# A change to a kernel

A Trainium2 kernel in raw Bass. Each change is traced through the code before it is run; then its result is given, and at the end why.

## The inputs

From the reference program:

~~~python
kernel_name = 'mk_gnn_ffn_d1_gnn_r16_15f1ed'
~~~

The reference program's inputs, by name, type and shape:

~~~text
x: float32 [3125, 256]
src: int32 [50000]
dst: int32 [50000]
L0_gnn_W: float32 [256, 2048]
L0_gnn_att_src: float32 [8, 256]
L0_gnn_att_dst: float32 [8, 256]
L0_gnn_bias: float32 [256]
L0_ffn_router_w: float32 [8, 256]
L0_ffn_w1: float32 [8, 256, 256]
L0_ffn_b1: float32 [8, 256]
L0_ffn_w2: float32 [8, 256, 256]
L0_ffn_b2: float32 [8, 256]
~~~

## The kernel

This version passes the check below. Parts that the changes do not touch are left out, as marked.

~~~python
from contextlib import ExitStack
import concourse.bass as bass
from concourse import mybir
F32 = mybir.dt.float32
I32 = mybir.dt.int32
U8 = mybir.dt.uint8
ALU = mybir.AluOpType
ACT = mybir.ActivationFunctionType
AX_X = mybir.AxisListType.X
PE, POOL = mybir.EngineType.PE, mybir.EngineType.Pool
P = 128
BIG = 1e30
# ... lines 13 to 17 left out
EXP_LOW = -87.0
LOG2E = 1.4426950408889634
ROUND = 12582912.0
EXP2_COEF = [1.53533621e-04, 1.33988746e-03, 9.61843736e-03, 5.55033247e-02, 2.40226479e-01, 6.93147203e-01]
CHUNKS = 16
BLK = 128
# ... lines 24 to 27 left out
HOME = 32
UNIT = 2
SPREAD = 20
OVER = SPREAD - UNIT
# ... lines 32 to 34 left out
TURN_BLOCKS = 4
# ... lines 36 to 46 left out
AGG_RING = 3
# ... lines 48 to 51 left out
def gat_moe_kernel(nc, x, src, dst, W, att_src, att_dst, gnn_bias, router_w, w1, b1, w2, b2, out):
# ... lines 53 to 56 left out
    TILES = -(-N // P)
    FULL = N // P
    LAST = N - FULL * P
    NB = -(-E // (BLK * 2 * QUAD)) * 2 * QUAD
    EP = NB * BLK
    TURN_ROWS = NB // TURN_BLOCKS
    RUN = TURN_BLOCKS * BLK
    TURN_LAST = E - (TURN_ROWS - 1) * RUN
    HOMES = P // HOME
    LAST_WHOLE = LAST // 16 * 16
    TURN_WHOLE = TURN_ROWS // 16 * 16
    NS = TILES * HOMES
    GB = CHUNKS * GROUP_KB
    ROOM = 2 * GB
    GROUPS = len(GROUP_PLAN)
    WHOLE = sum(kb == GROUP_KB for kb, _ in GROUP_PLAN)
# ... lines 73 to 78 left out
    PIECES = 2 * CHUNKS + 1
    assert TURN_BLOCKS * TURN_ROWS == NB and 0 < TURN_LAST <= RUN and TURN_ROWS <= P
    assert LOOK_UPS[-1][1] == TILES and H * CHUNKS == P and D == 2 * P and C == D and N < TILES * P
    assert first_of[GROUPS] == NB and LOOPED % 2 == 0 and LAST_BLOCKS % (2 * QUAD) == 0 and SLOT0 % QUAD == 0
    assert all(kb == GROUP_KB and ch == CHUNKS for kb, ch in GROUP_PLAN[:WHOLE])
    assert all(kb * ch == SHORT for kb, ch in GROUP_PLAN[WHOLE:-1]) and SHORT == SPREAD_RING * QUAD
    assert all((first_of[g] + SLOT0) % ROOM + first_of[g + 1] - first_of[g] <= ROOM for g in range(GROUPS - 2, GROUPS))
    assert SLOTS * H <= 512 and 2 * GB % (SPREAD_RING * QUAD) == 0 and TILES % UNROLL == 0 and NS % ACC_RING == 1
    BANK = 512 // (UNIT * H)
    MAX_PLACE = (ACC_RING - 1) * BANK + HOME // UNIT - 1
    assert MAX_PLACE < 128 and UNIT == 2 and BANK == 32 and NS < 128
# ... lines 90 to 102 left out
    assert FIRST_JOBS <= -(-(2 * (FIRST_TILES * P - P + LAST) - NX * (P - 1)) // P) and FIRST_TILES % UNROLL == 0 and FIRST_TILES <= TN_RING
    assert Y_RING == len(BASE_STORES) and BASE_STORES[-1][1] == TILES - UNROLL
# ... lines 105 to 107 left out
    assert N <= NOBODY
    slot_table = nc.dram_tensor("slot_table", [SLOT_ROWS + 2 * P, SLOT], F32).ap()
    MIRROR = TILES * P - 1
    with ExitStack() as ctx:
# ... lines 112 to 133 left out
        assert o <= RING
# ... lines 135 to 141 left out
        assert at_w1 + 4 * D <= at_W and at_raw0 + 2 * RAW <= at_x and at_agg0 + AGG <= RING
        assert at_x <= (first_of[WHOLE - 1] + SLOT0) % ROOM * ROW + GB * ROW
# ... lines 144 to 153 left out
        assert o <= at_x
# ... lines 155 to 162 left out
        assert o <= at_agg1
# ... lines 164 to 169 left out
        ahead_of = ring[0:1, o:o + N2 * len(FIVES) * NX].rearrange("p (j b) -> p j b", b=len(FIVES) * NX)
        o += N2 * len(FIVES) * NX
        assert o <= at_w1
        SCAN = GL + 5
        NSCAN = 11
        STAGE = HOME_COLS
        arena = sb("arena", [P, SPREAD_RING * QUAD * SPREAD * H + NSCAN * SCAN + ACC_RING * STAGE + NB * H])
        o = 0
        spread = arena[0:BLK, o:o + SPREAD_RING * QUAD * SPREAD * H].rearrange("p (q n) -> p q n", n=SPREAD * H)
        starts_in = arena[0:TURN_ROWS, o:o + RUN * H]
# ... lines 180 to 186 stand in the diff
        dst_keys = arena[0:TURN_ROWS, o:o + RUN].bitcast(I32)
        o += NSCAN * SCAN
        edges_i = arena[0:TURN_ROWS, o:o + 2 * RUN].bitcast(I32).rearrange("p (a n) -> p a n", a=2)
        edges_end = arena[TURN_ROWS // 32 * 32:TURN_ROWS, o:o + 2 * RUN].bitcast(I32)
        edges_f = arena[0:TURN_ROWS, o + 2 * RUN:o + 4 * RUN].rearrange("p (a n) -> p a n", a=2)
        assert 4 * RUN <= ACC_RING * STAGE
        stage = [arena[:, o + j * STAGE:o + (j + 1) * STAGE] for j in range(ACC_RING)]
        o += ACC_RING * STAGE
        score_d = arena[0:BLK, o:o + NB * H].rearrange("p (b h) -> p b h", h=H)
        home_f, first_f, even_f, slot_f, last_home_f, extra_f, row_f = (
# ... lines 197 to 200 left out
        assert 8 * NB <= NB * H
        assert RUN * H + 2 * NB <= SPREAD_RING * QUAD * SPREAD * H and RUN * H <= NSCAN * SCAN
# ... lines 203 to 217 left out
        assert o <= ARENA
        tT = [sb(f"tT{j}", [P, 2, P]) for j in range(2)]
        zero_rows = sb("zero_rows", [P, SLOT])
        start_rows = sb("start_rows", [TURN_ROWS, H])
        start_idx = sb("start_idx", [TURN_ROWS, 1], I32)
# ... lines 223 to 225 left out
        hot_room = sb("hot", [BLK, GB * SPREAD])
        hot = hot_room[:, :].rearrange("p (s d) -> p s d", d=SPREAD)
        same_node = hot_room[0:TURN_ROWS, 0:RUN]
# ... lines 229 to 232 left out
        ids = sb("ids", [P, HOME])
# ... lines 234 to 269 left out
        for n in (keep_cols, GL - BLK, SHORT * SPREAD, LAST_BLOCKS * SPREAD):
            spare.append(early[:, at:at + n])
            at += n
        assert at <= dead * H
        early_hot = [spare[n][0:BLK, :].rearrange("p (s d) -> p s d", d=SPREAD) for n in (2, 3)]
# ... lines 275 to 279 left out
        node_keys = sb("node_keys", [P, TILES])
        row_places = sb("row_places", [TURN_ROWS, 1], I32)
# ... lines 282 to 292 left out
        chunk_sel = sb("chunk_sel", [P, CHUNKS])
# ... lines 294 to 296 left out
        piece_in = sb("piece_in", [P, 6, CHUNKS])
# ... lines 298 to 304 left out
        piece_out = sb("piece_out", [P, 2, CHUNKS])
# ... lines 306 to 337 left out
        job_i = sb("job_i", [P, JOBS], I32)
        job_wait = sb("job_wait", [1, JOBS, CLOSE], I32)
        five_at = sb("five_at", [1, len(FIVES), NX])
        job_w = [sb(f"job_w{j}", [P, 2]) for j in range(3)]
        dest_wide = sb("dest_wide", [P, NX])
        banks = ctx.enter_context(nc.psum_tensor("banks", [P, 8, 512], F32))
        bank = [banks[:, j, :] for j in range(8)]
        xsT_bank = [bank[0], bank[3]]
        h_bank = [bank[1], bank[2]]
        y_bank = [bank[4], bank[5]]
        columns = banks[:, :, :].rearrange("p (k b) n -> p k (b n)", k=2)
# ... lines 349 to 354 stand in the diff
        in_edges, in_W, in_small = sem("in_edges"), sem("in_W"), sem("in_small")
        in_att = [sem(f"in_att{a}") for a in range(2)]
        edges_pad, keys_ready, dst_stored = sem("edges_pad"), sem("keys_ready"), sem("dst_stored")
        in_nodes = [sem(f"in_nodes{i}") for i in range(TILES // UNROLL)]
        in_proj_w, in_weights = sem("in_proj_w"), sem("in_weights")
        whole_done = sem("whole_done")
        dve_chain, pool_chain = sem("dve_chain"), sem("pool_chain")
        pool_mark = sem("pool_mark")
        consts_ready, moe_consts = sem("consts_ready"), sem("moe_consts")
        x_pad, node_pad = sem("x_pad"), sem("node_pad")
        edges_ready, edgesT_done, idx_ready = sem("edges_ready"), sem("edgesT_done"), sem("idx_ready")
        home_row_ready, home_bc_done, step_cols_ready, step_row_done, steps_ready = (
            sem("home_row_ready"), sem("home_bc_done"), sem("step_cols_ready"), sem("step_row_done"), sem("steps_ready"))
        blocks_counted = sem("blocks_counted")
# ... lines 369 to 379 left out
        filled_ready, score_dT_done, score_d_ready = sem("filled_ready"), sem("score_dT_done"), sem("score_d_ready")
# ... lines 381 to 386 left out
        alpha_scan, alphaT_done, alpha_ready, rescaled = (
            sem("alpha_scan"), sem("alphaT_done"), sem("alpha_ready"), sem("rescaled"))
# ... lines 389 to 418 left out
        def turned_bank(t):
            return bank[4 + t % 2] if t < TILES - UNROLL else bank[(7, 5)[t % 2]]
# ... lines 421 to 440 left out
        def blocks_of(g):
            return chunks_of(g) * kb_of(g)
        def got_of(g):
            return g % 2 if g < GROUPS - 2 else g - GROUPS + 4
        def got_by(g):
            return 16 * sum(blocks_of(i) for i in range(g + 1) if got_of(i) == got_of(g))
        block = ctx.enter_context(nc.Block())
        @block.sync
        def _(sp):
            for a, ends_of in ((1, dst), (0, src)):
                sp.dma_start(edges_i[0:TURN_WHOLE, a, :], ends_of[0:TURN_WHOLE * RUN].rearrange("(i n) -> i n", n=RUN))\
                    .then_inc(in_edges, 16)
            sp.wait_ge(edges_pad, 1)
            for a, ends_of in ((1, dst), (0, src)):
                for i in range(TURN_WHOLE, TURN_ROWS):
                    n = min(RUN, E - i * RUN)
                    sp.dma_start(edges_i[i:i + 1, a, 0:n], ends_of[i * RUN:i * RUN + n].rearrange("(i n) -> i n", i=1))\
# ... lines 458 to 466 left out
            sp.dma_start(starts_table[0:EP, :].rearrange("(i n) h -> i (n h)", n=RUN), starts_in)\
                .then_inc(starts_zeroed, 16)
            def load_scan(g):
# ... lines 470 to 475 left out
                line = dst_scan[g % 2]
                if g == 0:
                    sp.dma_start(line[0:H, 1:n + 2], bass.AP(tensor=dst_table.tensor, offset=0, ap=[[0, H], [1, n + 1]]))\
                        .then_inc(in_scan[g % 2], 16)
                    sp.dma_start(line[H:H * ch, 0:n + 2], bass.AP(tensor=dst_table.tensor, offset=n - 1, ap=[[n, ch - 1], [0, H], [1, n + 2]]))\
                        .then_inc(in_scan[g % 2], 16)
                elif g < GROUPS - 1:
                    sp.dma_start(line[0:H * ch, 0:n + 2], bass.AP(tensor=dst_table.tensor, offset=at - 1, ap=[[n, ch], [0, H], [1, n + 2]]))\
                        .then_inc(in_scan[g % 2], 16)
                else:
                    sp.dma_start(line[0:H * (ch - 1), 0:n + 2],
                                 bass.AP(tensor=dst_table.tensor, offset=at - 1, ap=[[n, ch - 1], [0, H], [1, n + 2]]))\
                        .then_inc(in_scan[g % 2], 16)
                    sp.dma_start(line[H * (ch - 1):H * ch, 0:n + 1], bass.AP(tensor=dst_table.tensor, offset=EP - n - 1, ap=[[0, H], [1, n + 1]]))\
# ... lines 490 to 504 left out
            sp.dma_start(starts_in, starts_table[0:EP, :].rearrange("(i n) h -> i (n h)", n=RUN))\
# ... lines 506 to 586 left out
        def _(pool):
            count = [0]
            def link(ins):
                count[0] += 1
                ins.then_inc(pool_chain, 1)
                pool.wait_ge(pool_chain, count[0])
# ... lines 593 to 599 left out
            pool.tensor_copy(ids[:, :], ids_i[:, :]).then_inc(consts_ready, 1)
            pool.wait_ge(consts_ready, 2)
            link(pool.tensor_scalar(node_keys[:, :], node_ids[:, :], -1.0, float(MIRROR), ALU.mult, ALU.add))
            link(pool.tensor_scalar(node_half[:, 0:TILES], node_keys[:, :], 0.5, None, ALU.subtract))
            pool.tensor_scalar(node_half[:, TILES:], node_keys[:, :], 0.5, None, ALU.add).then_inc(consts_ready, 1)
            link(pool.iota(row_places[:, :], pattern=[[0, 1]], base=TURN_ROWS - 1, channel_multiplier=-1))
# ... lines 606 to 615 left out
            pool.indirect_dma_start(dst_table.rearrange("(i n) -> i n", n=RUN), bass.IndirectOffsetOnAxis(row_places[:, 0:1], 0),
# ... lines 617 to 649 left out
            def far_blocks(g):
                pool.wait_ge(alpha_ready, g + 1)
                is_far = pool.value_load(far[0:1, g:g + 1], min_val=0, max_val=2 * NS)
                with pool.If(is_far > 0):
                    before_g = pool.value_load(far_before[0:1, g:g + 1], min_val=0, max_val=NB)
                    with pool.Fori(0, blocks_of(g) // 2) as s:
                        for j in range(2):
# ... lines 657 to 659 left out
                            pool.tensor_copy(far_rows[:, j, :].unsqueeze(1),
# ... lines 661 to 665 left out
                            with pool.If(more > 0):
                                with pool.Fori(0, more) as d:
# ... lines 668 to 670 left out
                                    to = pool.snap((at + d) % NS)
                                    pool.tensor_tensor(extra_rel[:, :], dst_far[:, bass.ds(b, 1)],
                                                       home_at[0:BLK, bass.ds(to, 1)], ALU.subtract)\
                                        .then_inc(extra_rel_ready, 1)
                                    pool.wait_ge(extra_rel_ready, n + 1)
                                    pool.tensor_tensor(extra_hot[:, 0, :], ids[0:BLK, :],
                                                       extra_rel[:, 0:1].to_broadcast([BLK, HOME]),
                                                       ALU.subtract).then_inc(extra_rel_ready2, 1)
# ... lines 679 to 683 left out
                                    pool.tensor_tensor(
                                        extra[:, bass.ds(n % 2, 1), :].rearrange("p o (d h) -> p o d h", h=H),
                                        extra_hot[:, :, :].unsqueeze(3).to_broadcast([BLK, 1, HOME, H]),
                                        alpha[:, bass.ds(b, 1), :].unsqueeze(2).to_broadcast([BLK, 1, HOME, H]),
# ... lines 688 to 706 left out
            for g in range(2, GROUPS - 1):
                far_blocks(g - 2)
                gather(g, 0, blocks_of(g))
# ... lines 710 to 712 left out
            gather(GROUPS - 1, now, blocks_of(GROUPS - 1))
# ... lines 714 to 785 left out
        def _(pe):
# ... lines 787 to 791 left out
            for a in (1, 0):
                for r in range(TURN_BLOCKS):
                    m = pe.transpose(bank[a][:, r * TURN_ROWS:(r + 1) * TURN_ROWS], edges_f[:, a, r * BLK:(r + 1) * BLK],
                                     ident[0:TURN_ROWS, 0:TURN_ROWS])
            m.then_inc(edgesT_done, 1)
            pe.wait_ge(dst_ready, 1)
            pe.matmul(bank[7][:, 0:NB], ones_row[0:1, :], dst_far[0:1, :], start=True, stop=True).then_inc(first_bc_done, 1)
            pe.matmul(bank[3][0:1, 0:NB], ident[:, BLK - 1:BLK], dst_far[:, :], start=True, stop=True).then_inc(last_row_done, 1)
            def turn_x(pair):
                if pair >= len(TURNED_BANKS):
                    pe.wait_ge(xT_ready, pair - len(TURNED_BANKS) + 1)
                for t in range(2 * pair, min(TILES, 2 * pair + 2)):
                    i = t // UNROLL
                    pe.wait_ge(in_x[i], 16 * (1 if i < TILES // UNROLL - 1 else 3))
                    for k in range(2):
                        at = t % 2 * D + k * P
                        m = pe.transpose(bank[TURNED_BANKS[pair % len(TURNED_BANKS)]][:, at:at + P], xn[:, t, k * P:(k + 1) * P],
                                         ident[:, :])
                m.then_inc(xT_done, 1)
            def mean_va(a):
                pe.wait_ge(va_summed, a + 1)
                for k in range(2):
                    m = pe.matmul(bank[(1, 3)[a]][:, 0:H], ones_sq[:, :], va[:, k, a * H:(a + 1) * H], start=(k == 0), stop=(k == 1))
                m.then_inc(va_mean_done, 1)
            def score(a, t):
                for k in range(2):
                    m = pe.matmul(bank[a][:, t * H:(t + 1) * H], xT[:, t, k * P:(k + 1) * P], va[:, k, a * H:(a + 1) * H],
# ... lines 819 to 840 left out
            for to, row in ((4, even_f), (5, home_f), (6, last_home_f)):
                m = pe.matmul(bank[to][:, 0:NB], ones_row[0:1, :], row[0:1, :], start=True, stop=True)
            m.then_inc(home_bc_done, 1)
            pe.wait_ge(step_cols_ready, 1)
            for c in range(2):
                m = pe.transpose(bank[2][0:1, c * P:(c + 1) * P], step_cols[:, c:c + 1], ident[:, :])
            m.then_inc(step_row_done, 1)
            for h in range(H):
                pe.wait_ge(filled_ready, h + 1)
                for r in range(TURN_BLOCKS):
                    m = pe.transpose(bank[h][:, r * TURN_ROWS:(r + 1) * TURN_ROWS], filled_in[:, h, r * BLK:(r + 1) * BLK],
                                     ident[0:TURN_ROWS, 0:TURN_ROWS])
# ... lines 853 to 855 left out
            def add_block(at, lhs, weights):
                for k in range(2):
                    m = pe.matmul(columns[:, k, bass.ds(at * (UNIT * H), SPREAD * H)], lhs[:, k * P:(k + 1) * P], weights,
                                  start=False, stop=True, skip_group_check=True)
                return m
            def turn_scores(g, kb):
                pe.wait_ge(e_ready, g + 1)
                for k in range(kb):
                    m = pe.transpose(turn_bank[:, k * BLK:(k + 1) * BLK], edge_e[:, k, :], ident[:, :])
                m.then_inc(eT_done, 1)
            def gather_pieces(g, chunks):
                pe.wait_ge(pieces_ready, g + 1)
                pe.matmul(turn_bank[0:H, JOIN_AT:JOIN_AT + 6 * CHUNKS], head_sel[0:H * chunks, :], piece_in[0:H * chunks, :, :],
# ... lines 869 to 873 left out
            def turn_alpha(g, kb, chunks):
                pe.wait_ge(alpha_scan, g + 1)
                to = alpha_bank[:, 0:chunks * kb * H].rearrange("p (c k h) -> p k c h", k=kb, h=H)
                for k in range(kb):
                    m = pe.transpose(to[:, k, :, :], buf_X[0:H * chunks, k * BLK:(k + 1) * BLK], ident[0:H * chunks, 0:H * chunks])
# ... lines 879 to 945 left out
            gather_pieces(0, CHUNKS)
            return_pieces(0)
            turn_alpha(0, GROUP_KB, CHUNKS)
# ... lines 949 to 953 left out
            for g in range(LOOPED, GROUPS):
                if g == GROUPS - 1:
                    pe.drain().then_inc(whole_done, 1)
                group(g, first_of[g] // QUAD, slot_of(first_of[g]), first_of[g] // QUAD % SPREAD_RING, blocks_of(g), min(g + 1, GROUPS - 1),
# ... lines 958 to 961 left out
            def project(t):
# ... lines 963 to 969 left out
                for k in range(2):
                    for h in range(H):
                        m = pe.matmul(bank[proj_bank(t)][:, 0:D], aggt[t % AGG_RING][:, k * H + h, :], W_sb[:, k, h * C:(h + 1) * C],
# ... lines 973 to 984 left out
            def router(s, t):
# ... lines 986 to 988 left out
                for k in range(2):
                    m = pe.matmul(bank[6][:, s * NX:(s + 1) * NX], tT[t % 2][:, k, :], router_sb[:, k, :],
                                  start=(k == 0), stop=(k == 1))
                m.then_inc(logit_done, 1)
            def positions(q):
                pe.wait_ge(taken_ready, q + 1)
                t1 = (q + 1) * UNROLL
                if t1 in (FIRST_TILES, TILES):
                    pe.matmul(bank[7][:, COUNTS], ones_sq[:, :], taken[:, t1, :], start=True, stop=True)
                pe.matmul(bank[7][:, POSITIONS], before_me[:, :], pick_tmp[:, :, :], start=True, stop=False)
                pe.matmul(bank[7][:, POSITIONS], ones_sq[:, :], taken[:, q * UNROLL:t1, :],
# ... lines 1000 to 1070 left out
        def _(act):
# ... lines 1072 to 1076 left out
            def count_blocks(n):
                if n >= 2:
                    act.wait_ge(blocks_counted, n - 1)
                act.activation(count_junk[n % 2], bank[7][:, 0:NB], ACT.Sign, bias=node_half[:, n:n + 1], scale=-1.0,
                               accum_out=counted[:, n:n + 1]).then_inc(blocks_counted, 1)
            for pair in range((TILES + 1) // 2):
# ... lines 1083 to 1086 left out
                act.copy(xT[:, t0:t1, :].rearrange("p t d -> p (t d)"),
                         bank[TURNED_BANKS[pair % len(TURNED_BANKS)]][:, 0:(t1 - t0) * D]).then_inc(xT_ready, 1)
            for n in range(TILES, 2 * TILES):
                count_blocks(n)
            for h in range(H):
                act.wait_ge(score_dT_done, h + 1)
                act.copy(score_d[:, :, h].rearrange("p (i r) -> p r i", r=TURN_BLOCKS),
                         bank[h][:, 0:NB].rearrange("p (r i) -> p r i", r=TURN_BLOCKS)[:, :, ::-1]).then_inc(score_d_ready, 1)
            act.wait_ge(score_d_ready, H)
            act.wait_ge(zeros_ready, 1)
            act.wait_ge(steps_ready, 1)
            for r in range(ACC_RING):
                act.copy(bank[r], zeros[:, 0:1].to_broadcast([P, 512]))
                act.copy(bank[r + 4], zeros[:, 0:1].to_broadcast([P, 512])).then_inc(acc_free, 1)
# ... lines 1101 to 1104 left out
            for v in range(NS):
# ... lines 1106 to 1118 left out
                act.copy(views[0], zeros[:, 0:1].to_broadcast([P, SLOTS * H]))
                act.wait_ge(drained, 2 * v + 2)
                act.copy(views[1], zeros[:, 0:1].to_broadcast([P, SLOTS * H])).then_inc(acc_free, 1)
                act.dma_start(agg_table[v], stage[j]).then_inc(stage_out[j], 16)
            act.wait_ge(in_small, 16 * 5)
            def own_part(t):
# ... lines 1125 to 1130 left out
                to = aggt[t % AGG_RING].rearrange("p (k h) (v n) -> p k h v n", k=2, n=HOME)[:, :, :, ::-1, ::-1]
                for k in range(2):
                    a = act.copy(to[:, k, :, :, OVER:HOME],
# ... lines 1134 to 1190 left out
        def _(dve):
            count = [0]
            def link(ins):
                count[0] += 1
                ins.then_inc(dve_chain, 1)
                dve.wait_ge(dve_chain, count[0])
            def inv_sqrt(chained, y, var, t, half_v):
                chained(dve.tensor_scalar(half_v, var, LN_EPS, None, ALU.add))
                chained(dve.tensor_single_scalar(t.bitcast(I32), half_v.bitcast(I32), 1, op=ALU.arith_shift_right))
                chained(dve.tensor_scalar(y.bitcast(I32), t.bitcast(I32), -1.0, RSQRT_MAGIC, ALU.mult, ALU.add))
                chained(dve.tensor_scalar(half_v, half_v, -0.5, None, ALU.mult))
                for _ in range(NEWTON_STEPS):
# ... lines 1203 to 1212 stand in the diff
                    link(dve.scalar_tensor_tensor(q, q, c, r, ALU.add, ALU.mult))
                link(dve.scalar_tensor_tensor(to, q, 1.0, u, ALU.add, ALU.mult))
            dve.memset(edges_end, N).then_inc(edges_pad, 1)
            dve.memset(zeros[:, :], 0.0).then_inc(zeros_ready, 1)
            link(dve.memset(ones_row[:, :], 1.0))
            dve.memset(starts_in, 0.0).then_inc(zero_ready, 1)
            dve.wait_ge(in_edges, 16 * 2 * (1 + TURN_ROWS - TURN_WHOLE))
            link(dve.tensor_scalar(edges_f[:, 1, :], edges_i[:, 1, ::-1], -1.0, float(MIRROR), ALU.mult, ALU.add))
            dve.tensor_copy(edges_f[:, 0, :], edges_i[:, 0, ::-1]).then_inc(edges_ready, 1)
            dve.tensor_copy(dst_keys, edges_f[:, 1, :]).then_inc(keys_ready, 1)
            dve.wait_ge(edgesT_done, 1)
            dve.tensor_copy(dst_far[:, :].rearrange("p (i r) -> p r i", r=TURN_BLOCKS),
                            bank[1][:, 0:NB].rearrange("p (r i) -> p r i", r=TURN_BLOCKS)[:, :, ::-1]).then_inc(dst_ready, 1)
            dve.tensor_copy(idx[:, :].rearrange("p (i r) -> p r i", r=TURN_BLOCKS),
                            bank[0][:, 0:NB].rearrange("p (r i) -> p r i", r=TURN_BLOCKS)[:, :, ::-1]).then_inc(idx_ready, 1)
# ... lines 1228 to 1235 left out
            def center_va(a):
                dve.wait_ge(va_mean_done, a + 1)
                some = va[:, :, a * H:(a + 1) * H]
                dve.scalar_tensor_tensor(some, bank[(1, 3)[a]][:, 0:H].unsqueeze(1).to_broadcast([P, 2, H]), -1.0 / D, some,
                                         ALU.mult, ALU.add).then_inc(va_ready, 1)
            def scale_scores(a):
                dve.wait_ge(score_done, a + 1)
                dve.tensor_tensor(score_all[:, :, a * H:(a + 1) * H], bank[a][:, 0:TILES * H].rearrange("p (t h) -> p t h", h=H),
                                  rstd[:, :].unsqueeze(2).to_broadcast([P, TILES, H]), ALU.mult).then_inc(score_ready, 1)
# ... lines 1245 to 1248 left out
            link(dve.tensor_copy(start_idx[:, :], edges_i[:, 1, RUN - 1:RUN]))
            dve.wait_ge(edges_ready, 1)
            link(dve.memset(same_node[:, 0:1], 0.0))
            link(dve.tensor_tensor(same_node[:, 1:RUN], edges_f[:, 1, 1:RUN], edges_f[:, 1, 0:RUN - 1], ALU.is_equal))
# ... lines 1253 to 1256 left out
            link(dve.tensor_copy(last_i[:, :], bank[3][0:1, 0:NB]))
# ... lines 1258 to 1266 left out
            link(dve.tensor_tensor(half[:, :], stats[:, :, 1], stats[:, :, 4], ALU.subtract))
# ... lines 1268 to 1272 left out
            for t in range(TILES):
                if t % 2 == 0:
                    dve.wait_ge(xT_done, t // 2 + 1)
                dve.tensor_scalar(xn[:, t, :], xn[:, t, :], mean[:, t:t + 1], rstd[:, t:t + 1],
                                  ALU.subtract, ALU.mult).then_inc(xn_ready, 1)
# ... lines 1278 to 1296 left out
            link(dve.tensor_single_scalar(row_tmp[:, :], last_i[:, :], 5, op=ALU.arith_shift_right))
            link(dve.tensor_copy(last_home_f[:, :], row_tmp[:, :]))
            link(dve.tensor_single_scalar(row_tmp[:, :], first_i[:, :], -UNIT, op=ALU.bitwise_and))
            link(dve.tensor_copy(even_f[:, :], row_tmp[:, :]))
            link(dve.tensor_copy(extra_f[:, :], last_i[:, :]))
            link(dve.tensor_tensor(extra_f[:, :], extra_f[:, :], even_f[:, :], ALU.subtract))
            link(dve.tensor_scalar(extra_f[:, :], extra_f[:, :], float(SPREAD), None, ALU.is_ge))
            link(dve.tensor_tensor(last_home_f[:, :], last_home_f[:, :], home_f[:, :], ALU.subtract))
            link(dve.scalar_tensor_tensor(extra_f[:, :], last_home_f[:, :], 1.0, extra_f[:, :], ALU.add, ALU.mult))
            link(dve.scalar_tensor_tensor(last_home_f[:, :], extra_f[:, :], -1.0, home_f[:, :], ALU.add, ALU.add))
            dve.sem_inc(home_row_ready, 1)
# ... lines 1308 to 1318 stand in the diff
            link(dve.scalar_tensor_tensor(inside[:, 0, :], block_of[:, :], float(BLK), inside[:, 0, :], ALU.mult, ALU.add))
            link(dve.tensor_copy(starts_at[:, :], inside[:, 0, :]))
            link(dve.tensor_single_scalar(starts_at[:, :], starts_at[:, :], 9, op=ALU.arith_shift_right))
            link(dve.tensor_copy(block_of[:, :], starts_at[:, :]))
            link(dve.scalar_tensor_tensor(inside[:, 0, :], block_of[:, :], -2.0 * RUN, inside[:, 0, :], ALU.mult, ALU.add))
            link(dve.tensor_scalar(inside[:, 0, :], inside[:, 0, :], float((TURN_ROWS - 1) * RUN), None, ALU.add))
            link(dve.tensor_tensor(inside[:, 0, :], inside[:, 0, :], trash_at[:, :], ALU.subtract))
            link(dve.tensor_tensor(inside[:, 0, :], inside[:, 0, :], inside[:, 1, :], ALU.mult))
            link(dve.tensor_tensor(inside[:, 0, :], inside[:, 0, :], trash_at[:, :], ALU.add))
            dve.tensor_copy(starts_at[:, :], inside[:, 0, :]).then_inc(starts_ready, 1)
            scale_scores(1)
            link(dve.tensor_copy(extras[:, :], extra_f[:, :]))
            link(dve.memset(extra_sum[:, 0:1], 0.0))
            link(dve.tensor_tensor_scan(extra_sum[:, 1:NB], extra_f[:, 0:NB - 1], extra_f[:, 0:NB - 1], 0.0, ALU.add, ALU.bypass))
            link(dve.tensor_copy(extra_before[:, :], extra_sum[:, :]))
            homes_q = home_f[:, :].rearrange("p (g b) -> p g b", b=QUAD)
            link(dve.tensor_tensor(span_f[:, :], homes_q[:, :, QUAD - 1], homes_q[:, :, 0], ALU.subtract))
# ... lines 1336 to 1344 left out
            for g0, g1 in alike:
                link(dve.tensor_scalar(far_f[:, 1, g0:g1], far_f[:, 0, g0:g1], float(blocks_of(g0)), None, ALU.mult))
            link(dve.memset(far_sum[:, 0:1], 0.0))
            link(dve.tensor_tensor_scan(far_sum[:, 1:GROUPS + 1], far_f[:, 1, :], far_f[:, 1, :], 0.0, ALU.add, ALU.bypass))
# ... lines 1349 to 1352 left out
            for to, row in ((b_home, home_f), (b_slot, slot_f), (b_first, first_f)):
                for some, of in at_bounds:
                    link(dve.tensor_copy(to[:, some], row[:, of]))
# ... lines 1356 to 1361 left out
            link(dve.tensor_scalar(b_tmp, b_tmp, 1.0, 512.0, ALU.subtract, ALU.mult))
# ... lines 1363 to 1365 left out
            link(dve.tensor_tensor(b_over, b_over, b_tmp, ALU.subtract))
# ... lines 1367 to 1380 left out
            link(dve.scalar_tensor_tensor(dst_rel[:, :], bank[4][0:BLK, 0:NB], -1.0, dst_far[:, :], ALU.mult, ALU.add))
            link(dve.tensor_scalar(reach_junk[0:BLK, :], dst_rel[:, :], float(SPREAD), None, ALU.is_ge))
            link(dve.scalar_tensor_tensor(dst_far[:, :], dst_far[:, :], 1.0, reach_junk[0:BLK, :], ALU.add, ALU.mult))
            link(dve.tensor_scalar(dst_far[:, :], dst_far[:, :], 1.0, None, ALU.subtract))
            home_ids = node_ids[:, 0:1]
            link(dve.tensor_copy(first_home_bc, bank[5][:, 0:NB]))
            link(dve.tensor_copy(last_home_bc, bank[6][:, 0:NB]))
            link(dve.tensor_scalar(reach_junk, first_home_bc, home_ids, None, ALU.is_le))
            link(dve.tensor_reduce(step_cols[:, 0:1], reach_junk, AX_X, ALU.add))
            link(dve.scalar_tensor_tensor(reach_junk, last_home_bc, home_ids, first_home_bc, ALU.min, ALU.subtract))
# ... lines 1391 to 1396 left out
            link(dve.tensor_copy(marks_f[:, :], bank[2][0:1, 0:NS]))
            link(dve.scalar_tensor_tensor(marks_f[:, :], bank[2][0:1, P:P + NS], 1024.0, marks_f[:, :], ALU.mult, ALU.add))
            link(dve.scalar_tensor_tensor(marks_f[:, :], need_f[:, 0, :], 2.0 ** 20, marks_f[:, :], ALU.mult, ALU.add))
            dve.tensor_copy(marks_to[:, :], marks_f[:, :]).then_inc(steps_ready, 1)
            link(dve.tensor_reduce(chunk_sel[:, :], ident[:, :].rearrange("p (c h) -> p c h", h=H), AX_X, ALU.add))
            link(dve.tensor_reduce(head_sel[:, :], ident[:, :].rearrange("p (c h) -> p h c", h=H), AX_X, ALU.add))
            link(dve.tensor_copy(head_selT[:, :].rearrange("p (c h) -> p c h", h=H),
                                 ident[0:H, 0:H].unsqueeze(1).to_broadcast([H, CHUNKS, H])))
            link(dve.memset(ones8[:, :], 1.0))
            link(dve.memset(piece_m[:, 0:1], -BIG))
            link(dve.memset(piece_s[:, 0:1], 0.0))
            link(dve.memset(piece_link[:, :], 0.0))
            dve.wait_ge(starts_in_sem, 16)
            dve.wait_ge(start_rows_in, 16)
# ... lines 1411 to 1417 stand in the diff
                j = g - (GROUPS - 2)
                if j >= 0:
                    return early_keep[j], early_first[j], early_last[j], early_hot[j], ends_of[j + 1], inner_of[j + 1]
                return keep, first_mask, last_mask, hot, ends_of[0], inner_of[0]
            def flags(g):
                keep, first_mask, last_mask, hot, ends, inner = masks(g)
                kb = kb_of(g)
                n = kb * BLK
                line = dst_scan[g % 2]
                dve.wait_ge(in_scan[g % 2], 16 * (2 if g == 0 else g // 2 + 1 + (g % 2 == 0) + (g == GROUPS - 1)))
                dve.tensor_tensor(keep[:, 0:n + 1], line[:, 0:n + 1], line[:, 1:n + 2], ALU.is_equal).then_inc(scan_read, 1)
# ... lines 1429 to 1442 stand in the diff
                kb, nb = kb_of(g), blocks_of(g)
                slot, b = slot_of(first_of[g]), first_of[g]
                dve.wait_ge(got[got_of(g)], got_by(g))
                here = min(nb, ROOM - slot)
                link(dve.tensor_tensor(edge_z[:, 0:here, :], rows[:, slot:slot + here, D:ROW], score_d[:, b:b + here, :], ALU.add))
                if here < nb:
                    link(dve.tensor_tensor(edge_z[:, here:nb, :], rows[:, 0:nb - here, D:ROW], score_d[:, b + here:b + nb, :],
                                           ALU.add))
                z = edge_z[:, 0:nb, :].rearrange("p (c k) h -> p k c h", k=kb)
                for k in range(kb):
                    link(dve.scalar_tensor_tensor(edge_e[:, k, 0:H * chunks_of(g)].rearrange("p (c h) -> p c h", h=H), z[:, k, :, :], NEG_SLOPE,
                                                  z[:, k, :, :], ALU.mult, ALU.max))
                dve.sem_inc(e_ready, 1)
            def local_softmax(g):
# ... lines 1457 to 1472 stand in the diff
                dve.tensor_tensor(piece_in[:, :, :], chunk_sel[:, :].unsqueeze(1).to_broadcast([P, 6, CHUNKS]),
                                  ends[:, :].unsqueeze(2).to_broadcast([P, 6, CHUNKS]), ALU.mult).then_inc(pieces_ready, 1)
                link(dve.tensor_scalar(M, M, SOFTMAX_EPS, None, ALU.add))
# ... lines 1476 to 1485 stand in the diff
                link(dve.tensor_copy(piece_all[:, :, 1:PIECES].rearrange("p q (c n) -> p q n c", n=2), pairs))
                link(dve.tensor_scalar(piece_reset[:, :], piece_link[:, :], 1.0, BIG, ALU.subtract, ALU.mult))
                F, X, U, V, R, Q = (b[:, :] for b in (piece_f, piece_x, piece_u, piece_n, piece_r, piece_q))
                M, S = piece_m[:, :], piece_s[:, :]
                back = piece_reset[:, 1:PIECES + 1][:, ::-1]
                link(dve.tensor_tensor_scan(F, piece_reset[:, 0:PIECES], M, -BIG, ALU.add, ALU.max))
# ... lines 1492 to 1498 stand in the diff
                link(dve.tensor_copy(S[:, 0:1], V[:, PIECES - 1:PIECES]))
                link(dve.tensor_scalar(V, V, SOFTMAX_EPS, None, ALU.add))
                link(dve.reciprocal(V, V))
                link(dve.tensor_tensor(F, X, V, ALU.mult))
                dve.tensor_scalar(fac_diag[:, :], ident[0:H, 0:H], piece_f[:, 0:1], None, ALU.mult).then_inc(fac_ready, 1)
            def weigh(g):
                keep, first_mask, last_mask, hot, ends, inner = masks(g)
                n = kb_of(g) * BLK
                X, T = buf_X[:, 0:n], buf_R[:, 0:n]
                dve.wait_ge(fac_done, g + 1)
                got_back = alpha_bank[:, FACTORS_AT + 1:FACTORS_AT + PIECES].rearrange("p (c n) -> p n c", n=2)
                link(dve.tensor_tensor(piece_out[:, :, :], got_back, chunk_sel[:, :].unsqueeze(1).to_broadcast([P, 2, CHUNKS]),
                                       ALU.mult))
                link(dve.tensor_copy(old_scale[:, :], alpha_bank[:, OLD_AT:OLD_AT + H]))
                link(dve.tensor_reduce(scale_ends[:, :], piece_out[:, :, :], AX_X, ALU.add))
                link(dve.tensor_scalar(scale_ends[:, :], scale_ends[:, :], 1.0, None, ALU.subtract))
# ... lines 1515 to 1521 stand in the diff
                            for row in (bound_main, bound_over)]
            def rescale(g, at, cols):
                if g > 0:
                    dve.wait_ge(block_done, first_of[g] + 1)
                    if g == GROUPS - 1:
                        dve.wait_ge(whole_done, 1)
                    dve.wait_ge(acc_free, at + 1)
                    for col in cols:
                        for k in range(2):
                            sums = columns[:, k, bass.ds(col, H)]
# ... lines 1532 to 1535 left out
            def spreads(g):
                keep, first_mask, last_mask, hot, ends, inner = masks(g)
                for q in range(blocks_of(g) // QUAD):
                    quad = first_of[g] // QUAD + q
                    if quad >= SPREAD_RING:
                        dve.wait_ge(block_done, (quad - SPREAD_RING + 1) * QUAD + 1)
                    s = quad % SPREAD_RING * QUAD
                    dve.tensor_tensor(
                        spread[:, s:s + QUAD, :].rearrange("p s (d h) -> p s d h", h=H),
                        hot[:, q * QUAD:(q + 1) * QUAD, :].unsqueeze(3).to_broadcast([BLK, QUAD, SPREAD, H]),
                        alphas_in_bank(g)[:, q * QUAD:(q + 1) * QUAD, :].unsqueeze(2).to_broadcast([BLK, QUAD, SPREAD, H]),
                        ALU.mult).then_inc(spread_ready, 1)
                    if q == 0:
                        keep_alpha(g)
            for g in range(GROUPS):
                if g < GROUPS - 2:
                    flags(g)
                if g == GROUPS - 3:
                    flags(GROUPS - 2)
                    flags(GROUPS - 1)
                if g == 0:
                    dve.wait_ge(score_d_ready, H)
                scores(g)
                local_softmax(g)
                join_pieces(g)
                at, cols = bound(g) if g else (0, ())
                divide(g)
                weigh(g)
                rescale(g, at, cols)
                dve.wait_ge(alphaT_done, g + 1)
                spreads(g)
            def over_part(t):
# ... lines 1568 to 1576 left out
                to = aggt[t % AGG_RING].rearrange("p (k h) (v n) -> p k h v n", k=2, n=HOME)[:, :, :, ::-1, ::-1]
                if t < EARLY:
                    for k in range(2):
                        dve.tensor_copy(to[:, k, :, :, OVER:HOME],
                                        raw[j][:, :, k, OVER:HOME, :].rearrange("p v n h -> p h v n"))
                for k in range(2):
                    if t:
                        dve.tensor_tensor(to[:, k, :, 0, 0:OVER], raw[j][:, 0, k, 0:OVER, :].rearrange("p n h -> p h n"),
                                          raw[(t - 1) % RAW_RING][:, HOMES - 1, k, HOME:SLOTS, :].rearrange("p n h -> p h n"),
                                          ALU.add)
                    else:
                        dve.tensor_copy(to[:, k, :, 0, 0:OVER], raw[j][:, 0, k, 0:OVER, :].rearrange("p n h -> p h n"))
                    a = dve.tensor_tensor(to[:, k, :, 1:HOMES, 0:OVER],
# ... lines 1590 to 1592 left out
            def bc(v, tiles):
                return v.unsqueeze(2).to_broadcast([P, tiles, NX])
            def add_node(t):
                dve.wait_ge(bias_added, t + 1)
                dve.wait_ge(proj_done, t + 1)
                dve.scalar_tensor_tensor(x_all[:, rows_of(t), :], bank[proj_bank(t)][:, 0:D], 1.0 / H, x_all[:, rows_of(t), :], ALU.mult, ALU.add)\
# ... lines 1599 to 1601 left out
            def normalise(t0, tiles):
# ... lines 1603 to 1605 left out
                link(dve.tensor_tensor(half[:, a], stats[:, a, 1], stats[:, a, 4], ALU.subtract))
# ... lines 1607 to 1611 left out
                for s in range(tiles):
# ... lines 1613 to 1616 left out
                    dve.tensor_scalar(tn[t % TN_RING][:, 0:D], x_all[:, rows_of(t), :], mean[:, t:t + 1], rstd[:, t:t + 1],
                                      ALU.subtract, ALU.mult).then_inc(tn_ready, 1)
            def parts(q):
                tiles = slice(q * UNROLL, (q + 1) * UNROLL)
                r = [row5[:, n, :] for n in range(8)]
                return tiles, r, rev_ids[:, :].unsqueeze(1).to_broadcast([P, UNROLL, NX])
            def shift_logits(q):
                tiles, r, rev = parts(q)
                dve.wait_ge(logit_done, tiles.stop)
                scores = bank[6][:, 0:UNROLL * NX].rearrange("p (s e) -> p s e", e=NX)
                link(dve.tensor_reduce(r[0], scores, AX_X, ALU.max))
                dve.tensor_tensor(logits[:, :, :], scores, bc(r[0], UNROLL), ALU.subtract).then_inc(shift_ready, 1)
# ... lines 1629 to 1658 left out
            def pick_weights(q):
# ... lines 1660 to 1664 left out
                link(dve.tensor_tensor(r[2], r[2], r[3], ALU.subtract))
                link(dve.tensor_tensor(tags[:, tiles, 2], r[2], r[5], ALU.mult))
            def places_in_lists(q):
                tiles, r, rev = parts(q)
                dve.wait_ge(pos_done, q + 1)
                link(dve.tensor_tensor(probs[:, :, :], bank[7][:, POSITIONS].rearrange("p (s e) -> p s e", e=NX),
                                       slot_base[:, :].unsqueeze(1).to_broadcast([P, UNROLL, NX]), ALU.add))
# ... lines 1672 to 1681 left out
            def count_jobs(n):
                if n == 0:
                    dve.wait_ge(pos_done, FIRST_TILES // UNROLL)
                    link(dve.tensor_copy(counts_i[:, :], bank[7][:, COUNTS]))
                else:
                    dve.wait_ge(pos_done, TILES // UNROLL)
                    link(dve.tensor_copy(counts[:, :], bank[7][:, COUNTS]))
# ... lines 1689 to 1695 left out
                if n:
                    link(dve.tensor_tensor(dest_wide[:, :], dest_wide[:, :], first_lists[:, :], ALU.subtract))
                link(dve.tensor_tensor_scan(list_ends[:, :], dest_wide[:, :], dest_wide[:, :], 0.0, ALU.add, ALU.bypass))
                if n == 0:
                    link(dve.tensor_scalar(dest_wide[:, :], list_ends[:, :], float(FIRST_JOBS), None, ALU.min))
                    link(dve.tensor_copy(first_lists[:, 0:1], dest_wide[:, 0:1]))
                    link(dve.tensor_tensor(first_lists[:, 1:], dest_wide[:, 1:], dest_wide[:, 0:NX - 1], ALU.subtract))
# ... lines 1703 to 1707 left out
            def job_lists(n):
                cols, room, wide, ids_of, (lists, at, tmp) = job_parts(n)
                ends_of = list_ends[:, :].unsqueeze(1).to_broadcast(wide)
                link(dve.tensor_tensor(room, ids_of.unsqueeze(2).to_broadcast(wide), ends_of, ALU.is_ge))
# ... lines 1712 to 1714 left out
                link(dve.tensor_tensor(at, ids_of, at, ALU.subtract))
                link(dve.tensor_scalar(job_rev[:, cols], lists, -1.0, float(NX), ALU.mult, ALU.add))
            def job_rows(n):
                cols, room, wide, ids_of, (lists, at, tmp) = job_parts(n)
                if n:
                    link(dve.tensor_tensor(room, job_rev[:, cols].unsqueeze(2).to_broadcast(wide),
                                           rev_ids[:, :].unsqueeze(1).to_broadcast(wide), ALU.is_equal))
                    link(dve.tensor_tensor(room, room, first_lists[:, :].unsqueeze(1).to_broadcast(wide), ALU.mult))
# ... lines 1723 to 1733 left out
            def first_waits():
# ... lines 1735 to 1737 left out
                dve.tensor_scalar(job_wait[:, cols, :], tmp[0:1, :].unsqueeze(2).to_broadcast([1, FIRST_JOBS, CLOSE]), 16.0, None,
                                  ALU.mult).then_inc(job_waits_ready, 1)
            def compare_rows(last):
# ... lines 1741 to 1745 left out
                link(dve.tensor_tensor(ahead_of, row_at.unsqueeze(2).to_broadcast(wide),
                                       five_at[:, :, :].rearrange("p q e -> p (q e)").unsqueeze(1).to_broadcast(wide), ALU.is_ge))
            def count_fives(to):
                lists = job_tmp[0:1, 0, FIRST_JOBS:]
                link(dve.tensor_reduce(to, ahead_of, AX_X, ALU.add))
                link(dve.scalar_tensor_tensor(to, lists, -float(len(FIVES)), to, ALU.mult, ALU.add))
# ... lines 1752 to 1881 left out
~~~

## The check

Each version is built for the chip and then run in the instruction-level simulator with its race detector on. The run must end, and the outputs must be finite and agree with the reference within bounds. A version can fail by a data race, a semaphore race, a deadlock, NaN or inf, wrong values, a read of memory that it has not written, or a refusal by the build. The simulator fills memory that was never written with NaN and refuses most reads of bytes that still belong to an earlier tile.

## Change 1, to the kernel above

~~~diff
--- before.py
+++ after.py
@@ -180,7 +180,7 @@
         is_before = arena[:, o:o + TILES * BLK].rearrange("p (t j) -> p t j", j=BLK)
         first_i, last_i = (arena[0:1, o + RUN * H + n * NB:o + RUN * H + (n + 1) * NB].bitcast(I32) for n in range(2))
         o += SPREAD_RING * QUAD * SPREAD * H
-        keep, reset, first_mask, last_mask, buf_F, buf_M, buf_X, buf_U, buf_N, buf_R, buf_Q = (
+        keep, reset, first_mask, last_mask, buf_F, buf_M, buf_X, buf_U, buf_N, buf_R, _ = (
             arena[:, o + n * SCAN:o + (n + 1) * SCAN] for n in range(NSCAN))
         filled_in = arena[0:TURN_ROWS, o:o + RUN * H].rearrange("p (h n) -> p h n", h=H)
         node_block = arena[:, o:o + TILES * BLK].bitcast(I32).rearrange("p (t j) -> p t j", j=BLK)
@@ -349,6 +349,10 @@
         turn_bank, alpha_bank = bank[3], bank[7]
         JOIN_AT, FACTORS_AT, OLD_AT = GL, GL, GL + 64
         assert JOIN_AT + 6 * CHUNKS <= 512 and FACTORS_AT + PIECES <= OLD_AT and OLD_AT + H <= 512
+        ids_row = bank[3][:, 480:480 + SPREAD]
+        keys_row = bank[7][:, 480:480 + TILES]
+        same_row = bank[7][0:TURN_ROWS, 0:RUN]
+        assert JOIN_AT + 6 * CHUNKS <= 480 and NB <= 480 and 480 + TILES <= 512
         def alphas_in_bank(g):
             return alpha_bank[:, 0:blocks_of(g) * H].rearrange("p (b h) -> p b h", h=H)
         in_x = [sem(f"in_x{i}") for i in range(TILES // UNROLL)]
@@ -1203,10 +1207,10 @@
                     chained(dve.tensor_tensor(t, y, y, ALU.mult))
                     chained(dve.tensor_tensor(t, t, half_v, ALU.mult))
                     chained(dve.scalar_tensor_tensor(y, t, 1.5, y, ALU.add, ALU.mult))
-            def exp(to, x, u, n, r, q):
-                link(dve.tensor_scalar(r, x, LOG2E, EXP_LOW * LOG2E, ALU.mult, ALU.max))
-                link(dve.tensor_scalar(n, r, ROUND, ROUND, ALU.add, ALU.subtract))
-                link(dve.tensor_tensor(r, r, n, ALU.subtract))
+            def exp(to, x, scaled, u, n, r, q):
+                link(dve.tensor_scalar(scaled, x, LOG2E, EXP_LOW * LOG2E, ALU.mult, ALU.max))
+                link(dve.tensor_scalar(n, scaled, ROUND, ROUND, ALU.add, ALU.subtract))
+                link(dve.tensor_tensor(r, scaled, n, ALU.subtract))
                 link(dve.tensor_scalar(u.bitcast(I32), n, 127.0, 2.0 ** 23, ALU.add, ALU.mult))
                 link(dve.tensor_scalar(q, r, EXP2_COEF[0], None, ALU.mult))
                 for c in EXP2_COEF[1:]:
@@ -1308,11 +1312,14 @@
             dve.wait_ge(node_block_in, 16 * TILES)
             dve.wait_ge(starts_zeroed, 16)
             dve.wait_ge(consts_ready, 5)
-            node_bc = node_keys[:, :].unsqueeze(2).to_broadcast([P, TILES, BLK])
+            link(dve.tensor_copy(keys_row, node_keys[:, :]))
+            link(dve.tensor_copy(ids_row, ids[:, 0:SPREAD]))
+            node_bc = keys_row.unsqueeze(2).to_broadcast([P, TILES, BLK])
             for n, op in enumerate((ALU.is_lt, ALU.is_le)):
                 link(dve.tensor_tensor(is_before, node_block, node_bc, op))
                 link(dve.tensor_reduce(inside[:, n, :], is_before, AX_X, ALU.add))
             dve.wait_ge(blocks_counted, 2 * TILES)
+            link(dve.tensor_copy(same_row, same_node))
             link(dve.tensor_tensor(inside[:, 1, :], inside[:, 1, :], counted[:, TILES:], ALU.add))
             link(dve.tensor_tensor(inside[:, 1, :], inside[:, 1, :], counted[:, 0:TILES], ALU.subtract))
             link(dve.tensor_tensor(inside[:, 1, :], inside[:, 1, :], inside[:, 0, :], ALU.is_gt))
@@ -1411,7 +1418,7 @@
             link(dve.tensor_copy(starts_in[:, 0:H], start_rows[:, :]))
             values = starts_in.rearrange("p (n h) -> p h n", h=H)
             for h in range(H):
-                dve.tensor_tensor_scan(filled_in[:, h, :], same_node, values[:, h, :], 0.0, ALU.mult, ALU.add)\
+                dve.tensor_tensor_scan(filled_in[:, h, :], same_row, values[:, h, :], 0.0, ALU.mult, ALU.add)\
                     .then_inc(filled_ready, 1)
             dve.wait_ge(score_dT_done, H)
             def masks(g):
@@ -1429,14 +1436,14 @@
                 dve.wait_ge(scan_read, g + 1)
                 link(dve.memset(first_mask[:, 0:1], 1.0))
                 link(dve.memset(last_mask[:, n - 1:n], 1.0))
-                link(dve.tensor_tensor_scan(first_mask[:, 1:n], keep[:, 1:n], keep[:, 1:n], 1.0, ALU.mult, ALU.bypass))
-                link(dve.tensor_tensor_scan(last_mask[:, 0:n - 1][:, ::-1], keep[:, 1:n][:, ::-1], keep[:, 1:n][:, ::-1], 1.0,
-                                            ALU.mult, ALU.bypass))
+                unread = ids_row[:, 0:1].to_broadcast([P, n - 1])
+                link(dve.tensor_tensor_scan(first_mask[:, 1:n], keep[:, 1:n], unread, 1.0, ALU.mult, ALU.bypass))
+                link(dve.tensor_tensor_scan(last_mask[:, 0:n - 1][:, ::-1], keep[:, 1:n][:, ::-1], unread, 1.0, ALU.mult, ALU.bypass))
                 link(dve.tensor_copy(ends[:, 4:5], keep[:, 0:1]))
                 link(dve.tensor_copy(ends[:, 5:6], first_mask[:, n - 1:n]))
                 link(dve.tensor_scalar(inner[:, :], ends[:, 5:6], -1.0, 1.0, ALU.mult, ALU.add))
                 link(dve.tensor_tensor(hot[:, 0:blocks_of(g), :],
-                                       ids[0:BLK, 0:SPREAD].unsqueeze(1).to_broadcast([BLK, blocks_of(g), SPREAD]),
+                                       ids_row.unsqueeze(1).to_broadcast([BLK, blocks_of(g), SPREAD]),
                                        dst_rel[:, first_of[g]:first_of[g + 1]].unsqueeze(2)
                                        .to_broadcast([BLK, blocks_of(g), SPREAD]), ALU.is_equal))
             def scores(g):
@@ -1457,16 +1464,16 @@
                 keep, first_mask, last_mask, hot, ends, inner = masks(g)
                 n = kb_of(g) * BLK
                 link(dve.tensor_scalar(reset[:, 0:n + 1], keep[:, 0:n + 1], 1.0, BIG, ALU.subtract, ALU.mult))
-                F, M, X, U, V, R, Q = (b[:, 0:n] for b in (buf_F, buf_M, buf_X, buf_U, buf_N, buf_R, buf_Q))
+                F, M, U, V, R = (b[:, 0:n] for b in (buf_F, buf_M, buf_U, buf_N, buf_R))
                 both = slice(0, n, n - 1)
                 dve.wait_ge(eT_done, g + 1)
                 line = turn_bank[:, 0:n]
                 link(dve.tensor_tensor_scan(F, reset[:, 0:n], line, -BIG, ALU.add, ALU.max))
                 link(dve.tensor_tensor_scan(M[:, ::-1], reset[:, 1:n + 1][:, ::-1], F[:, ::-1], -BIG, ALU.add, ALU.max))
-                link(dve.tensor_tensor(X, line, M, ALU.subtract))
+                link(dve.tensor_tensor(line, line, M, ALU.subtract))
                 link(dve.tensor_copy(ends[:, 0:2], M[:, both]))
-                exp(X, X, U, V, R, Q)
-                link(dve.tensor_tensor_scan(F, keep[:, 0:n], X, 0.0, ALU.mult, ALU.add))
+                exp(line, line, line, U, V, R, line)
+                link(dve.tensor_tensor_scan(F, keep[:, 0:n], line, 0.0, ALU.mult, ALU.add))
                 link(dve.tensor_tensor_scan(M[:, ::-1], reset[:, 1:n + 1][:, ::-1], F[:, ::-1], -BIG, ALU.add, ALU.max))
                 link(dve.tensor_copy(ends[:, 2:4], M[:, both]))
                 link(dve.tensor_tensor(ends[:, 3:4], ends[:, 3:4], inner[:, :], ALU.mult))
@@ -1476,10 +1483,10 @@
                 link(dve.reciprocal(M[:, 0:BLK], M[:, 0:BLK]))
             def divide(g):
                 n = kb_of(g) * BLK
-                X, M = buf_X[:, 0:n], buf_M[:, 0:n]
+                line, M = turn_bank[:, 0:n], buf_M[:, 0:n]
                 if n > BLK:
                     link(dve.reciprocal(M[:, BLK:n], M[:, BLK:n]))
-                link(dve.tensor_tensor(X, X, M, ALU.mult))
+                link(dve.tensor_tensor(line, line, M, ALU.mult))
             def join_pieces(g):
                 dve.wait_ge(pieces_done, g + 1)
                 pairs = turn_bank[0:H, JOIN_AT:JOIN_AT + 6 * CHUNKS].rearrange("p (q n c) -> p q n c", q=3, n=2)
@@ -1492,7 +1499,7 @@
                 link(dve.tensor_tensor_scan(V[:, ::-1], back, F[:, ::-1], -BIG, ALU.add, ALU.max))
                 link(dve.tensor_tensor(X, M, V, ALU.subtract))
                 link(dve.tensor_copy(M[:, 0:1], V[:, PIECES - 1:PIECES]))
-                exp(X, X, U, V, R, Q)
+                exp(X, X, R, U, V, R, Q)
                 link(dve.tensor_tensor(X, X, S, ALU.mult))
                 link(dve.tensor_tensor_scan(F, piece_link[:, 0:PIECES], X, 0.0, ALU.mult, ALU.add))
                 link(dve.tensor_tensor_scan(V[:, ::-1], back, F[:, ::-1], -BIG, ALU.add, ALU.max))
@@ -1515,7 +1522,7 @@
                 link(dve.tensor_tensor(scale_ends[:, 1:2], scale_ends[:, 1:2], inner[:, :], ALU.mult))
                 link(dve.tensor_scalar(T, first_mask[:, 0:n], scale_ends[:, 0:1], 1.0, ALU.mult, ALU.add))
                 link(dve.scalar_tensor_tensor(T, last_mask[:, 0:n], scale_ends[:, 1:2], T, ALU.mult, ALU.add))
-                dve.tensor_tensor(X, X, T, ALU.mult).then_inc(alpha_scan, 1)
+                dve.tensor_tensor(X, turn_bank[:, 0:n], T, ALU.mult).then_inc(alpha_scan, 1)
             def bound(g):
                 at = dve.value_load(bound_home[0:1, g - 1:g], min_val=0, max_val=NS - 1)
                 return at, [dve.value_load(row[0:1, g - 1:g], min_val=0, max_val=ACC_RING * 512 - H)
~~~

### Trace

1. The hunks, in the diff's order.
 - Arena: the eleventh scan buffer loses the name `buf_Q`; the layout stays the same.
 - New PSUM views: `ids_row` = bank 3, columns 480 to 480+SPREAD = 500; `keys_row` = bank 7, columns 480 to 480+TILES; `same_row` = bank 7, partitions 0 to TURN_ROWS, columns 0 to RUN = 4·128 = 512.
 - `exp` gains the operand `scaled`.
 - The node-start stage copies `node_keys`, `ids` and, after a wait, `same_node` into those views.
 - The fill scans read `same_row`; `flags` reads `ids_row`.
 - `local_softmax`, `divide` and `weigh` use `turn_bank` (bank 3) where `buf_X` and `buf_Q` stood.
 - The `join_pieces` call of `exp` passes R as `scaled`.

2. Are the new operands legal? The Trainium skill's PSUM page says VectorE may take at most one tensor input from PSUM; a second is read as zeros.
 - `line - M`: one PSUM, one SBUF.
 - In `exp` on `line`: `r = scaled - n` has `line` and buf_N; `(q + c) * r` has `line` and buf_R; the last step has `line` and buf_U.
 - The sum scan takes `keep` and `line`; `divide` takes `line` and M; `weigh` takes `turn_bank` and T.
 - `hot` takes `ids_row` and `dst_rel`; the mask scans take `keep` and `unread`; `is_before` takes `node_block` and `keys_row`; the fill scan takes `same_row` and `values`.

 Each has exactly one PSUM input, and every PSUM write is fp32. BLK is 128, so the full-partition `ids_row` matches `hot`.

3. Does `exp` keep its values? For the softmax, `scaled` = `line`; n and r are made before `q` overwrites `line`; u comes from n. Nothing later needs the scaled value. For the pieces, `scaled` = R gives `r = R - n` in place, as before. The mask scans with `unread` and `ALU.bypass` need bypass to return the running product; `extra_sum` uses an add/bypass pair as a running sum, so the second tensor's value does not enter, and finite ids do no harm.

4. Does bank 3 keep `ids_row` to the last group? PE writes `turn_bank[:, k*BLK:...]` below GL and JOIN_AT up to JOIN_AT+96, and the assert puts that at most at 480. The transposes of `filled_in` go to `bank[h]` for h = 0 to 7, columns below NB, and `NB <= 480` holds bank 3 clear. The accumulators come from `bank[r]` and `bank[r + 4]`; with `turn_bank` and `alpha_bank` at 3 and 7 they stay off both. TURNED_BANKS is left out; the DVE loop has waited for every `xT_done` before the copies, so PE's turned writes are over, but whether ACT's reads of them are over rests partly on unseen lines.

5. Is `line` safe through a group? Group 0: `scores` ends with `sem_inc(e_ready)`, PE transposes, DVE waits `eT_done` ≥ 1, and works on `line` with linked steps. PE's next write into bank 3 waits on `pieces_ready`. After that increment DVE's printed work up to `pieces_done` is on M, in SBUF. `divide` follows `join_pieces`, so after `pieces_done`. `weigh` reads `turn_bank` and increments `alpha_scan`. Middle group g: `turn_scores` for the next group needs a later `e_ready`, which DVE raises after waiting on `alphaT_done` ≥ g+1, and PE's turn_alpha waits on that `alpha_scan`. The order closes.

6. Is `same_row` overwritten early? It follows `dve.wait_ge(blocks_counted, 2 * TILES)`, so ACT is done with `bank[7][:, 0:NB]`. It covers `keys_row`, whose last reader is the linked `is_before` loop before that wait. PE's write into bank 7 for h = 7 waits `filled_ready` ≥ 8, which the eighth scan raises on finishing. For h = 0 to 6 PE is in banks 0 to 6 while DVE reads bank 7. It holds.

7. Is `keys_row` ordered against ACT in bank 7? ACT's reads: `act.activation(count_junk[n % 2], bank[7][:, 0:NB], ...)`, n from 0 to 2·TILES−1. The first two have no `blocks_counted` wait; a middle one, n = TILES, sits in `for n in range(TILES, 2 * TILES)`; the last raises the count to 2·TILES. DVE's waits before `link(dve.tensor_copy(keys_row, node_keys[:, :]))` are `node_block_in`, `starts_zeroed` and `consts_ready` ≥ 5. None printed covers the second half of the counts; the wait for 2·TILES comes after the two `is_before` passes. So DVE writes bank 7, then reads it twice over TILES·128 elements, with nothing shown ordering that against ACT's reads of the same bank on all 128 partitions. The columns are disjoint (0 to NB, 480 and up), so no bytes are corrupted by overlap.

8. Does disjointness clear it? The PSUM page says it does not: any two of these engines on one bank and quadrant at once collide, disjoint columns and read-with-read included, and the guard must be by bank × quadrant. The old operand `node_keys` was in SBUF, so the overlap is new. The gather into `node_block` may depend on the first TILES counts through unseen lines; that would not cover the second half, for which the later wait exists.

9. A second place: `flags(0)` reads `ids_row` in bank 3 after `dve.wait_ge(score_dT_done, H)`, while ACT may still run `act.copy(score_d..., bank[h]...)` for h = 3. DVE's `dve.wait_ge(score_d_ready, H)` comes only after `flags(0)`. This is another same-bank pair without a wait, this time two reads.

10. Weighing. Arithmetic, operand rules, retained values and the softmax's order hold. The fault met first is the `keys_row` copy into bank 7 beside ACT's counting, then its `is_before` reads; the bank 3 reads of `flags(0)` come second. It stays open whether the detector objects to disjoint columns or whether an unseen wait orders them. The forecast is a PSUM bank conflict, with a pass nearly as likely.

Verdict before the run: it fails with a data race (chance of passing: 44 in 100).

### Result

The version failed with a data race.

~~~text
PsumBankConflict: PSUM bank conflict (core 0): DVE WRITE(banks) and the earlier Activation READ(banks) both use PSUM bank 7, partitions 0-31, and nothing orders them: the earlier instruction is Activation instruction #66 and engine DVE is only synchronized with Activation instructions through #41.
Prior Instruction I-19148 : ACT Activation wait:S[blocks_counted]>=48 out=[dt.float32@ring_set+15240:[[25344, 128], [1, 392]], dt.float32@counted_set+49:[[50, 128], [1, 1]]] in=[dt.float32@banks_set+3584:[[4096, 128], [1, 392]], dt.float32@node_half_set+49:[[50, 128], [1, 1]], -1, 0] func=ActivationFunctionType.Sign  update:S[blocks_counted]++1
Current Instruction I-24670 : DVE TensorCopy wait:S[consts_ready]>=5 out=[dt.float32@banks_set+4064:[[4096, 128], [1, 25]]] in=[dt.float32@node_keys_set:[[25, 128], [1, 25]]]  update:S[dve_chain]++1
~~~

## Trying a fix

Steps 7 and 8 found it: ACT #66, waiting `blocks_counted` ≥ 48, is count n = 49 on bank 7, while DVE, synchronized through #41, executes the `keys_row` copy. The wait for 2·TILES must precede it. Step 9's bank 3 reads need `score_d_ready` before `flags(0)`.

~~~diff
--- before.py
+++ after.py
@@ -1313,4 +1313,5 @@
             dve.wait_ge(starts_zeroed, 16)
             dve.wait_ge(consts_ready, 5)
+            dve.wait_ge(blocks_counted, 2 * TILES)
             link(dve.tensor_copy(keys_row, node_keys[:, :]))
             link(dve.tensor_copy(ids_row, ids[:, 0:SPREAD]))
@@ -1319,5 +1320,4 @@
                 link(dve.tensor_tensor(is_before, node_block, node_bc, op))
                 link(dve.tensor_reduce(inside[:, n, :], is_before, AX_X, ALU.add))
-            dve.wait_ge(blocks_counted, 2 * TILES)
             link(dve.tensor_copy(same_row, same_node))
             link(dve.tensor_tensor(inside[:, 1, :], inside[:, 1, :], counted[:, TILES:], ALU.add))
@@ -1422,4 +1422,5 @@
                     .then_inc(filled_ready, 1)
             dve.wait_ge(score_dT_done, H)
+            dve.wait_ge(score_d_ready, H)
             def masks(g):
                 j = g - (GROUPS - 2)
@@ -1561,6 +1562,4 @@
                     flags(GROUPS - 2)
                     flags(GROUPS - 1)
-                if g == 0:
-                    dve.wait_ge(score_d_ready, H)
                 scores(g)
                 local_softmax(g)
~~~

All 50 counts now end before DVE touches bank 7, and ACT's earlier `xT` copies precede the second loop's counts in its queue, which also covers `ids_row`. All ACT score copies end before `flags(0)` reads bank 3. Neither producer is seen to need later DVE work, so a deadlock is unlikely. The remaining risk is another bank 3 or 7 user in left-out lines, such as the looped groups on PE. Chance of passing: 82 in 100.

The patched version passed the check.

The pass confirms that the moved `blocks_counted` wait orders the new bank 7 accesses, and no later conflict showed; the patched version was not run on a chip. It cures the fault and keeps every new view. It gives up the overlap of the two `is_before` passes with ACT's counts. Waiting for all H score copies before `flags(0)` is more than bank 3 needs, since the copy for h = 3 is the fourth. That hunk was not tested alone.

## Why change 1 failed

The deciding rule, from the message and the PSUM page, is that two engines must be ordered per bank and 32-partition quadrant, whatever columns they use. Before the change DVE read the keys from SBUF, so the wait after the `is_before` passes was early enough. On a chip harm needs the accesses to coincide: by that page the error is raised, colliding reads return wrong data and a colliding write is mostly dropped, though one colliding only with a read landed intact.

The trace in hindsight. Step 7 decided it, with step 8 supplying the rule. The result settles step 10's doubts: the detector does object to disjoint columns, and no unseen wait orders the pair. Step 4's reliance on left-out ACT lines for bank 3 is eased by the patched version: the moved wait also precedes the `ids_row` copy, and the `xT` copies printed before ACT's second counting loop are in order before those counts.

Step 9's pair, `flags(0)` reading `ids_row` while ACT may still copy from `bank[3]`, is ordered in the patched version by the earlier `score_d_ready` wait. No run shows that fault alone, so it is a likely one.

To carry over. When a change moves an SBUF operand into spare columns of a PSUM bank, list every access by another engine to that bank over the operand's whole life, and for each that shares a 32-partition quadrant with the new accesses find what orders the two, in either direction, disjoint columns or not.
